# A change to a kernel

A Trainium2 kernel in raw Bass for eight cores. Each change is traced through the code before it is run; then its result is given, and at the end why.

## The inputs

The reference program's inputs, by name, type and shape, before any split over the cores:

~~~text
L0_attn_x: float32 [8, 4096, 1024]
L0_attn_W: float32 [1024, 1024]
L0_attn_b: float32 [1024]
L0_ffn_w1: float32 [4096, 1024]
L0_ffn_b1: float32 [4096]
L0_ffn_w2: float32 [1024, 4096]
L0_ffn_b2: float32 [1024]
L1_attn_Wk: float32 [1024, 1024]
L1_attn_Wv: float32 [1024, 1024]
L1_attn_Wo: float32 [1024, 1024]
L1_attn_freqs: float32 [1024]
L1_ffn_W_in: float32 [2040, 1024]
L1_ffn_b_in: float32 [2040]
L1_ffn_W_out: float32 [1024, 2040]
~~~

## The kernel

This version passes the check below. Parts that the changes do not touch are left out, as marked.

~~~python
import contextlib
import math
import numpy as np
import ml_dtypes
import concourse.bass as bass
import concourse.mybir as mybir
from concourse.bass_utils import run_bass_kernel_spmd
F32 = mybir.dt.float32
BF16 = mybir.dt.bfloat16
I32 = mybir.dt.int32
F8 = mybir.dt.float8e4
AF = mybir.ActivationFunctionType
ALU = mybir.AluOpType
AX = mybir.AxisListType
D = 1024
T = 4096
NKT = 8
NTT = 32
NCH = 8
TREE_DEPTH = 7
TREE_PAR = 8
N_NODES = 255
N_INNER = 127
NTILE = 2 * TREE_PAR
# ... lines 25 to 35 left out
def _tree_slots():
    src = np.full(NTILE * 128, -1, dtype=np.int64)
# ... lines 38 to 43 left out
def _tree_paths():
# ... lines 45 to 55 left out
            need[col, which] -= 1.0 if right else 0.0
            c = up
    return np.concatenate([inner, leaf], 1).astype(BF), need
_PATHS, _NEED = _tree_paths()
def _band_patch():
    Cm = np.zeros((128, 146), dtype=np.float32)
    for i in range(128):
        for w in range(146):
            delta = i - (w - 9)
            Cm[i, w] = -0.01 * (10.0 - min(abs(delta), 10.0))
    return Cm
def host_prep(inp):
    f32 = np.float32
# ... lines 69 to 75 stand in the diff
    c["b1_col"] = cont(inp["L0_ffn_b1"].astype(f32).reshape(32, 128).T)
    c["w2T"] = cont(inp["L0_ffn_w2"].astype(f32).T)
    c["b2_row"] = cont(inp["L0_ffn_b2"].astype(f32).reshape(1, 1024))
    c["WvT"] = cont(inp["L1_attn_Wv"].astype(f32).T)
    c["WoT"] = cont(inp["L1_attn_Wo"].astype(f32).T)
    c["fr_col"] = cont(inp["L1_attn_freqs"].astype(f32).reshape(8, 128).T)
    slot = _tree_slots()
    used = slot >= 0
    WinP = np.zeros((NTILE * 128, D), dtype=f32)
    binP = np.zeros(NTILE * 128, dtype=f32)
    WoutP = np.zeros((D, NTILE * 128), dtype=f32)
    WinP[used] = inp["L1_ffn_W_in"].astype(f32)[slot[used]]
    binP[used] = inp["L1_ffn_b_in"].astype(f32)[slot[used]]
    WoutP[:, used] = inp["L1_ffn_W_out"].astype(f32)[:, slot[used]]
    c["WinT"] = cont(WinP.T)
    c["bin_col"] = cont(binP.reshape(NTILE, 128).T)
    c["WoutT"] = cont(WoutP.T)
    c["identf"] = np.eye(128, dtype=f32)
    c["ident"] = np.eye(128, dtype=f32).astype(BF)
    c["eps_col"] = np.full((128, 1), 1e-5, dtype=f32)
    c["band"] = _band_patch()
    c["iota512_row"] = np.arange(512, dtype=f32).reshape(1, 512)
    c["paths"] = _PATHS
    c["need"] = _NEED
    c["halfpi"] = np.full((128, 1), HALF_PI, dtype=f32)
# ... lines 101 to 107 stand in the diff
    "fr_col": ([128, 8], F32), "WinT": ([1024, NTILE * 128], F32),
    "bin_col": ([128, NTILE], F32), "WoutT": ([NTILE * 128, 1024], F32),
    "identf": ([128, 128], F32), "ident": ([128, 128], BF16), "band": ([128, 146], F32),
    "eps_col": ([128, 1], F32),
    "iota512_row": ([1, 512], F32), "paths": ([128, 256], BF16),
    "need": ([128, 2], F32), "halfpi": ([128, 1], F32),
}
class Ctx:
    def __init__(self, nc, es, block):
        self.nc, self.es, self.block = nc, es, block
        self.t = {}
def _sb(a, b):
    return b * (b + 1) // 2 + a
# ... lines 121 to 130 left out
FILL = [_fill_order(s) for s in range(NCH)]
# ... lines 132 to 135 left out
def stage_attn(ctx, x_dram, xn_dram, e_dram, x1p_dram, s1_dram):
    nc, bl, es = ctx.nc, ctx.block, ctx.es
    base = (nc.sbuf_base + 31) // 32 * 32
    K = 1024
    def at(name, cols, dtype, off):
        return nc.alloc_sbuf_tensor_at("at_" + name, [128, cols], dtype, offset=base + off)
    fT = at("fT", NTT * 1024, BF16, 0)
    fC = at("fC", NCH * 4096, BF16, 64 * K)
    wn = at("wn", NKT * 1024, BF16, 128 * K)
# ... lines 145 to 157 left out
    ident = at("ident", 128, BF16, 198 * K + 2304)
# ... lines 159 to 161 left out
    zr = at("zr", 2 * 32, F32, 198 * K + 2880)
    zt = at("zt", 8, F32, 198 * K + 3136)
    inv = at("inv", 8, F32, 198 * K + 3168)
    bcol = at("bcol", 8, F32, 198 * K + 3200)
    epsc = at("epsc", 1, F32, 198 * K + 3232)
    band = at("band", 146, F32, 198 * K + 3264)
    zc = at("zc", 2 * 512, F32, 202 * K)
    a1 = at("a1", NTT, F32, 207 * K + 256)
    assert base + 207 * K + 768 <= nc.sbuf_usable_end - 32
    w1s = [at("w1s0", 4096, BF16, 120 * K), at("w1s1", 4096, BF16, 56 * K)]
    sg = at("sg", 2 * 2048, F8, 202 * K)
    w1n = at("w1n", 4096, BF16, 176 * K)
# ... lines 174 to 180 stand in the diff
        return es.enter_context(nc.semaphore("at_" + name))
    es_ps = contextlib.ExitStack()
    pfe = [es_ps.enter_context(nc.psum_tensor("at_fe%d" % b, [128, 1024], F32)) for b in range(2)]
    ptx = [es_ps.enter_context(nc.psum_tensor("at_tx%d" % b, [128, 512], F32)) for b in range(2)]
    ptf = [es_ps.enter_context(nc.psum_tensor("at_tf%d" % b, [128, 512], F32)) for b in range(2)]
    def bank(u):
        return pfe[(u % 4) // 2][:, (u % 2) * 512:(u % 2 + 1) * 512]
    def use_f(q, j):
        return 8 * q + 4 * _sb(0, q) + j
    def use_e(e, q):
        return 8 * (q + 1) + e
    ld_c, ld_id, ld_b2 = sem("ld_c"), sem("ld_id"), sem("ld_b2")
    ld_w = [sem("ld_w%d" % g) for g in range(4)]
    ld_x = [sem("ld_x%d" % b) for b in range(4)]
# ... lines 195 to 202 stand in the diff
    act_mr, act_x = sem("act_mr"), sem("act_x")
    dve_st, dve_ag, dve_rs, dve_n, dve_tx = sem("dve_st"), sem("dve_ag"), sem("dve_rs"), sem("dve_n"), sem("dve_tx")
    dve_mx, dve_cm, dve_ct, dve_nm, dve_dg = sem("dve_mx"), sem("dve_cm"), sem("dve_ct"), sem("dve_nm"), sem("dve_dg")
    dve_sub, dve_te = sem("dve_sub"), sem("dve_te")
    dve_inv, dve_o, dve_1, dve_0 = sem("dve_inv"), sem("dve_o"), sem("dve_1"), sem("dve_0")
    gp_0, gp_band, gp_b, gp_z, gp_zp = sem("gp_0"), sem("gp_band"), sem("gp_b"), sem("gp_z"), sem("gp_zp")
    ld_s = [[sem("ld_s%d%d" % (b, p)) for p in range(2)] for b in range(2)]
    st_s = [sem("st_s%d" % p) for p in range(2)]
    ld_n, act_s, dve_a, dve_a1 = sem("ld_n"), sem("act_s"), sem("dve_a"), sem("dve_a1")
    N_C = 3
    def xn_of(i):
        return (xn if i % 4 < 2 else xn2)[:, (i % 2) * D:(i % 2 + 1) * D]
    n_half = 2 * _sb(7, 7) + 2
    def e_half(a, q, r):
        return 2 * _sb(a, q) + r // 2
# ... lines 218 to 230 left out
    def sync_prog(sync):
        d = ctx.t
        sync.dma_start(out=ident[:], in_=d["d_ident"]).then_inc(ld_id, 16)
        for i in range(4):
            sync.dma_start(out=xt[:, i * D:(i + 1) * D], in_=x_dram[i * 128:(i + 1) * 128, :]).then_inc(ld_x[i], 16)
# ... lines 236 to 239 left out
        for q in range(NCH):
            if q + 1 < NCH:
                for s in range(4):
                    i = 4 * (q + 1) + s
                    sync.wait_ge(dve_n, i - 3)
                    sync.dma_start(out=xt[:, s * D:(s + 1) * D], in_=x_dram[i * 128:(i + 1) * 128, :]).then_inc(ld_x[s], 16)
# ... lines 246 to 248 left out
        for s in range(NCH):
            for pos, (t, turned) in enumerate(FILL[s]):
                g = 8 * s + pos
                a, b = min(s, t), max(s, t)
                for h in range(2):
                    n = 2 * _sb(a, b) + h
                    sync.wait_ge(st_e[n % 4], 16 * (n // 4 + 1))
                if g < 3:
                    sync.wait_ge(pe_e, 4 * _sb(g, 7) + 4)
                else:
                    sync.wait_ge(act_x, g - 2)
                sync.dma_start(out=ein[g % 3][:], in_=e_dram[_sb(a, b)]).then_inc(ld_e[g % 3], 16)
    bl.sync(sync_prog)
    def pool_prog(gpsimd):
        d = ctx.t
        gpsimd.memset(rm[:], -3.0e38).then_inc(gp_0, 1)
# ... lines 265 to 272 stand in the diff
            nonlocal n_zp
            g = 8 * s + pos
            t = FILL[s][pos][0]
            first = not any(not FILL[s][p][1] for p in range(pos))
            n = _n_plain(s) + sum(not FILL[s][p][1] for p in range(pos))
            c = zc[:, (s % 2) * 512:(s % 2 + 1) * 512]
            a = aT[s % 2][:, t * 2048:(t + 1) * 2048]
            gpsimd.wait_ge(act_x, g + 1)
            if first and s >= 2:
                gpsimd.wait_ge(pe_z, s - 1)
            if n:
                gpsimd.wait_ge(gp_z, n)
# ... lines 285 to 304 left out
        for q in range(NCH):
            for a in range(q + 1):
                for h in range(2):
                    n = 2 * _sb(a, q) + h
                    gpsimd.wait_ge(act_fe, use_e(2 * n + 1, q) + 1)
                    todo = [(r, bands(a, q, r)) for r in (2 * h, 2 * h + 1) if bands(a, q, r)]
                    for m, (r, (c0, w, b0)) in enumerate(todo):
# ... lines 312 to 316 left out
                            gpsimd.wait_ge(gp_band, n_b)
                    gpsimd.dma_start(out=e_dram[_sb(a, q)][:, h * 1024:(h + 1) * 1024],
                                     in_=est[:, (n % 4) * 1024:(n % 4 + 1) * 1024]).then_inc(st_e[n % 4], 16)
                    for p in range(2):
                        c = (n - 3 - 3 * p) // 6
                        if n == 6 * c + 3 + 3 * p and 0 <= c < 8:
                            if c >= 2:
                                gpsimd.wait_ge(act_s, 2 * (c - 2) + p + 1)
                            gpsimd.dma_start(out=w1s[c % 2][:, p * 2048:(p + 1) * 2048],
                                             in_=d["d_w1T"][:, (2 * c + p) * 2048:(2 * c + p + 1) * 2048]).then_inc(ld_s[c % 2][p], 16)
                    if q == NCH - 1 and a == 0 and h == 0:
                        for p in range(2):
# ... lines 329 to 359 stand in the diff
        for s in range(NCH):
            order = [(1.0, 3, 0)]
            for pos in range(8):
                if s + 1 < NCH and not FILL[s + 1][pos][1]:
                    order.append((3 * pos + 7.5, 0, pos))
            for r in range(4):
                order.append((8 * (r + 1) + 0.5, 1, r))
                if r:
                    order.append((8 * r + 4.5, 2, r))
                elif s:
                    order.append((4.5, 2, 0))
            for _, kind, n in sorted(order):
# ... lines 372 to 380 left out
    def pe_prog(tensor):
        def turn_x(i):
# ... lines 383 to 385 left out
            dst = ptx[i % 2].bitcast(BF16)
            for k in range(NKT):
                ins = tensor.transpose(dst[:, k * 128:(k + 1) * 128], xn_of(i)[:, k * 128:(k + 1) * 128], ident[:])
            ins.then_inc(pe_tx, 1)
        def turn_f(i):
# ... lines 391 to 393 left out
            dst = ptf[i % 2].bitcast(BF16)
            for j in range(NKT):
                ins = tensor.transpose(dst[:, j * 128:(j + 1) * 128],
                                       fC[:, q * 4096 + j * 512 + b * 128:q * 4096 + j * 512 + (b + 1) * 128], ident[:])
            ins.then_inc(pe_tf, 1)
        def turn_cm(q):
            if q == 1:
                tensor.wait_ge(ld_c, 16 * N_C)
            tensor.wait_ge(dve_cm, _sb(0, q))
# ... lines 403 to 414 left out
        def turn_a(s, pos, h):
            ri = _n_turned(s) + sum(FILL[s][p][1] for p in range(pos))
            u = 2 * ri + h
            if h == 0:
                tensor.wait_ge(act_x, 8 * s + pos + 1)
            if u >= 2:
                tensor.wait_ge(dve_te, u - 1)
            else:
                tensor.wait_ge(dve_ct, 6)
            dst = ptx[u % 2].bitcast(BF16)
            for b in range(2):
                for r in range(4):
                    c = (ri % 2) * 2048 + r * 512 + (2 * h + b) * 128
# ... lines 428 to 433 stand in the diff
            tensor.wait_ge(dve_tx, 4 * (q + 1))
            for j in range(NKT):
                u = use_f(q, j)
                if q == 0 and j % 2 == 0:
                    tensor.wait_ge(ld_w[j // 2], 16)
# ... lines 439 to 445 stand in the diff
                for i in range(2):
                    turn_x(4 * (q + 1) + i)
            tensor.wait_ge(act_fe, use_f(q, NKT - 1) + 1)
            for a in range(q + 1):
                for r in range(4):
                    n = 4 * a + r
                    e = 4 * _sb(a, q) + r
                    u = use_e(e, q)
                    tensor.wait_ge(act_fe, u - 3)
                    for k in range(NKT):
                        ins = tensor.matmul(bank(u), fC[:, a * 4096 + k * 512 + r * 128:a * 4096 + k * 512 + (r + 1) * 128],
                                            fC[:, q * 4096 + k * 512:q * 4096 + (k + 1) * 512],
                                            start=(k == 0), stop=(k == NKT - 1))
                    ins.then_inc(pe_e, 1)
                    if n < 4:
                        turn_f(4 * q + n)
                    if n < 2 and q + 1 < NCH:
                        turn_x(4 * (q + 1) + 2 + n)
                    if n == 2 and q >= 2:
                        turn_cm(q - 1)
                    if q == NCH - 1:
                        if n == 8:
# ... lines 468 to 486 stand in the diff
                        else:
                            tensor.wait_ge(act_x, 8 * s + pos + 1)
                    for n in range(2):
                        for b in range(4):
# ... lines 491 to 505 stand in the diff
                        else:
                            tensor.wait_ge(dve_inv, s)
                        for b in range(4):
                            ins = tensor.matmul(ptf[1][:, b:b + 1], zc[:, (s % 2) * 512 + b * 128:(s % 2) * 512 + (b + 1) * 128],
# ... lines 510 to 521 stand in the diff
            scalar.wait_ge(dve_ag, 2 * pair + 2)
            if pair >= 2:
                scalar.wait_ge(dve_rs, pair - 1)
            b = pair % 2
            v = st[:, b * 32:(b + 1) * 32].rearrange("p (i c) -> p i c", i=2)[:, :, 13]
            scalar.activation(out=sd[:, 2 * b:2 * b + 2], in_=v, func=AF.Sqrt, bias=epsc[:, 0:1]).then_inc(act_sq, 1)
        def copy_e(a, q, r):
            e = 4 * _sb(a, q) + r
            n = e // 2
            scalar.wait_ge(pe_e, e + 1)
            if n >= 4 and r % 2 == 0:
                scalar.wait_ge(st_e[n % 4], 16 * (n // 4))
                scalar.wait_ge(dve_mx, n - 3)
            o = (n % 4) * 1024 + (r % 2) * 512
            scalar.copy(out=est[:, o:o + 512], in_=bank(use_e(e, q))).then_inc(act_fe, 1)
# ... lines 537 to 553 left out
        def weigh(s, pos):
            g = 8 * s + pos
            t, turned = FILL[s][pos]
            if turned:
                ri = _n_turned(s) + sum(FILL[s][p][1] for p in range(pos))
# ... lines 559 to 573 left out
            else:
                np_ = _n_plain(s) + sum(not FILL[s][p][1] for p in range(pos))
# ... lines 576 to 579 left out
                elif s == 1:
                    scalar.wait_ge(pe_e, 4 * (_sb(7, 7) + 1))
# ... lines 582 to 589 left out
        for q in range(NCH):
            for j in range(NKT):
                u = use_f(q, j)
                scalar.wait_ge(pe_f, 8 * q + j + 1)
                scalar.activation(out=fC[:, q * 4096 + j * 512:q * 4096 + (j + 1) * 512], in_=bank(u), func=AF.Identity,
                                  bias=bcol[:, j:j + 1]).then_inc(act_fe, 1)
                if q + 1 < NCH and j in ((2, 5) if q == 0 else (0, 1)):
                    root(2 * (q + 1) + (j in (1, 5)))
            for a in range(q + 1):
                for r in range(4):
                    n = 4 * a + r
                    copy_e(a, q, r)
                    if n < 4:
                        copy_tf(4 * q + n)
                    if r % 2 == 1:
                        at_half = e_half(a, q, r)
                        for c in range(8):
                            for p in range(2):
                                if at_half == 6 * c + 12 + p:
                                    keep_s(c, p)
                            for p in range(2):
                                if at_half == 6 * c + 11 + p:
                                    sign1(c, p)
                    if q == NCH - 1:
# ... lines 614 to 620 stand in the diff
            for pos in range(8):
                weigh(s, pos)
    bl.scalar(act_prog)
    def dve_prog(vector):
        def stats(i):
            pair, w = i // 2, i % 2
            b = pair % 2
            c = st[:, b * 32 + w * 16:b * 32 + w * 16 + 16]
            vector.wait_ge(ld_x[i % 4], 16 * (i // 4 + 1))
            if w == 0 and pair >= 2:
                vector.wait_ge(act_sq, pair - 1)
            x = xt[:, (i % 4) * D:(i % 4 + 1) * D]
# ... lines 633 to 656 left out
        def maxima(a, q, h):
            n = 2 * _sb(a, q) + h
            e = est[:, (n % 4) * 1024:(n % 4 + 1) * 1024]
            vector.wait_ge(act_fe, use_e(2 * n + 1, q) + 1)
# ... lines 661 to 688 left out
        def shift(s):
            vector.wait_ge(dve_mx, 2 * _sb(s, 7) + 2)
# ... lines 691 to 710 left out
        def keep_a(s, pos):
            ri = _n_turned(s) + sum(FILL[s][p][1] for p in range(pos))
            t = FILL[s][pos][0]
            if s >= 2:
                vector.wait_ge(pe_c, 4 * (s - 1))
            elif s == 1:
                vector.wait_ge(pe_e, 4 * (_sb(7, 7) + 1))
# ... lines 718 to 729 left out
                vector.tensor_reduce(out=z, in_=zr[:, (s % 2) * 32:(s % 2 + 1) * 32].rearrange("p (r t) -> p r t", r=4)[:, :, s + 1:8],
                                     op=ALU.add, axis=AX.X).then_inc(dve_1, 1)
                n_1[0] += 1
                vector.wait_ge(dve_1, n_1[0])
                vector.tensor_add(out=z, in0=ptf[1][:, 0:4], in1=z).then_inc(dve_1, 1)
                n_1[0] += 1
                vector.wait_ge(dve_1, n_1[0])
                vector.reciprocal(out=inv[:, (s % 2) * 4:(s % 2 + 1) * 4], in_=z).then_inc(dve_inv, 1)
            else:
                vector.reciprocal(out=inv[:, (s % 2) * 4:(s % 2 + 1) * 4], in_=ptf[1][:, 0:4]).then_inc(dve_inv, 1)
        def rows(i):
            s, r = i // 4, i % 4
# ... lines 742 to 748 stand in the diff
            vector.wait_ge(ld_n, 16 * (c + 1))
            vector.tensor_reduce(out=a1[:, 4 * c + jj:4 * c + jj + 1], in_=w1n[:, jj * 1024:(jj + 1) * 1024], op=ALU.add,
                                 axis=AX.X, apply_absolute_value=True).then_inc(dve_a, 1)
        def item(s, pos):
            if FILL[s][pos][1]:
                keep_a(s, pos)
            else:
                less(s, pos)
        vector.memset(epsc[:], LN_EPS).then_inc(dve_0, 1)
        for i in range(4):
            stats(i)
        normalize(0)
# ... lines 761 to 765 left out
        for q in range(NCH):
# ... lines 767 to 771 left out
            for a in range(q + 1):
                for h in range(2):
                    n = 2 * a + h
                    maxima(a, q, h)
                    if n == 0 and q >= 2:
                        keep_cm(q - 1)
                    if q + 2 < NCH:
                        for i in range(4):
                            if n == (i // 2 if q == 0 else 2 * q - 2 + i):
                                stats(4 * (q + 2) + i)
                    if q == NCH - 1:
                        if n == 1:
# ... lines 784 to 790 stand in the diff
        spread(1)
        for s in range(NCH):
            if s == 0:
                keep_cm(7)
                shift(7)
            order = [(7.0, 2, 0)]
            for pos in range(8):
                order.append((3 * pos + 5.5, 0, pos))
            for r in range(3):
                order.append((8 * (r + 1) + 0.5, 1, r))
            for jj in range(4):
                order.append((3 * jj + 13.0, 3, jj))
            for _, kind, n in sorted(order):
# ... lines 804 to 819 left out
    ctx.at = dict(a1=a1, warm=warm, epsc=epsc, st_xT=st_xT, st_s=st_s, st_o=st_o, pe_t=pe_t, pe_c=pe_c, pe_mr=pe_mr, act_mr=act_mr,
                  dve_te=dve_te, dve_ct=dve_ct, dve_inv=dve_inv, dve_o=dve_o, dve_a=dve_a, dve_a1=dve_a1, gp_b=gp_b, gp_z=gp_z)
def place_fg(ctx):
    nc, es = ctx.nc, ctx.es
    base = (nc.sbuf_base + 31) // 32 * 32
    K = 1024
    t = {}
    def at(name, cols, dtype, off):
        t[name] = nc.alloc_sbuf_tensor_at("fg_" + name, [128, cols], dtype, offset=base + off)
    at("wout", NTILE * 1024, BF16, 128 * K)
    at("wo", NKT * 1024, BF16, 64 * K)
    at("msk", NTILE * 512, BF16, 80 * K)
    at("win", NKT * NTILE * 128, BF16, 32 * K)
# ... lines 833 to 836 left out
    at("rr", 2 * NKT * 512, BF16, 0)
# ... lines 838 to 847 left out
    off = 205 * K + 256
    for name, cols, dtype, size in (("ones", 512, BF16, 2), ("paths", 256, BF16, 2), ("binc", NTILE, F32, 4),
# ... lines 850 to 852 left out
        at(name, cols, dtype, off)
        off += (cols * size + 31) // 32 * 32
    assert base + off <= nc.sbuf_usable_end - 32
# ... lines 856 to 860 left out
def stage_ffn(ctx, xn_dram, x1p_dram, s1_dram, x1_dram, xn1_dram):
    nc, bl, es = ctx.nc, ctx.block, ctx.es
    base = (nc.sbuf_base + 31) // 32 * 32
    K = 1024
    fg, fg_sem = ctx.fg, ctx.fg_sem
    fg_wv, fg_win, fg_wout, fg_wo, fg_xn = fg["wv"], fg["win"], fg["wout"], fg["wo"], fg["xn"]
# ... lines 867 to 871 left out
    def at(name, cols, dtype, off):
        return nc.alloc_sbuf_tensor_at("ff_" + name, [128, cols], dtype, offset=base + off)
# ... lines 874 to 884 left out
    ident = at("ident", 128, BF16, 207 * K + 512)
# ... lines 886 to 890 left out
    a1, at_st_o, at_dve_o = att["a1"], att["st_o"], att["dve_o"]
    def hC(q):
        return hCs[q == 1]
    def sem(name):
        return es.enter_context(nc.semaphore("ff_" + name))
    es_ps = contextlib.ExitStack()
    po = [es_ps.enter_context(nc.psum_tensor("ff_po%d" % b, [128, 1024], F32)) for b in range(2)]
    ph = [es_ps.enter_context(nc.psum_tensor("ff_ph%d" % b, [128, 512], F32)) for b in range(2)]
    pt = [es_ps.enter_context(nc.psum_tensor("ff_pt%d" % b, [128, 512], F32)) for b in range(2)]
# ... lines 900 to 904 left out
    st_x = [sem("st_x%d" % b) for b in range(4)]
    st_n = [sem("st_n%d" % b) for b in range(2)]
    pe_a, pe_h, pe_o, pe_t = sem("pe_a"), sem("pe_h"), sem("pe_o"), sem("pe_t")
    act_s, act_h = sem("act_s"), sem("act_h")
    dve_0, dve_2, dve_a2 = sem("dve_0"), sem("dve_2"), sem("dve_a2")
    dve_o, dve_x, dve_b, dve_g = sem("dve_o"), sem("dve_x"), sem("dve_b"), sem("dve_g")
    dve_p, dve_i, dve_n, dve_t, act_q = sem("dve_p"), sem("dve_i"), sem("dve_n"), sem("dve_t"), sem("act_q")
    xn_src = xn_dram.rearrange("p (k t) -> p k t", k=NKT)
    xn1_out = xn1_dram.rearrange("p (k t) -> p k t", k=NKT)
    def sync_prog(sync):
        d = ctx.t
        def load_xc(q):
# ... lines 917 to 923 stand in the diff
                sync.wait_ge(st_n[b], 16 * 2 * (q + 1))
            sync.dma_start(out=fg_xn[:, q * 4096:(q + 1) * 4096].rearrange("p (k t) -> p k t", k=NKT),
                           in_=xn1_out[:, :, q * 512:(q + 1) * 512]).then_inc(fg_ldxn[q], 16)
        sync.dma_start(out=ident[:], in_=d["d_ident"]).then_inc(ld_c, 16)
        sync.dma_start(out=b1[:], in_=d["d_b1_col"]).then_inc(ld_c, 16)
        sync.wait_ge(att["st_xT"], 16 * NCH)
        sync.wait_ge(att["pe_t"], 2 * _n_turned(NCH))
        load_xc(0)
        for p in range(2):
            sync.wait_ge(att["st_s"][p], 16 * 8)
        sync.wait_ge(att["pe_c"], 4 * (NCH - 1))
        for c in range(8):
            sync.dma_start(out=sw1.bitcast(BF16)[:, c * 2048:(c + 1) * 2048], in_=s1_dram[c]).then_inc(ld_s1[c], 16)
        sync.wait_ge(att["dve_a"], 4 * NCH)
        sync.wait_ge(att["gp_z"], _n_plain(NCH))
        for i in range(4):
            load_x(i)
        sync.wait_ge(att["gp_b"], NTT)
        load_xc(1)
        sync.wait_ge(pe_h, NTT)
        load_xc(2)
        sync.wait_ge(pe_h, 2 * NTT)
        load_xc(3)
        for i in range(NTT + 1):
            if i >= 2:
                j = i - 2
                sync.wait_ge(dve_t, j + 1)
                sync.dma_start(out=xn1_out[:, :, j * 128:(j + 1) * 128],
                               in_=xs[:, (j % 2) * D:(j % 2 + 1) * D].rearrange("p (k t) -> p k t", k=NKT)).then_inc(st_n[j % 2], 16)
                if j + 4 < NTT:
                    sync.wait_ge(st_x[j % 4], 16 * (j // 4 + 1))
# ... lines 955 to 977 left out
    def pool_prog(gpsimd):
# ... lines 979 to 996 left out
        gpsimd.dma_start(out=fg_wout[:].rearrange("p (k n) -> p k n", k=NTILE),
# ... lines 998 to 1002 left out
    def pe_prog(tensor):
        def turn(i):
# ... lines 1005 to 1009 left out
            dst = pt[i % 2].bitcast(BF16)
            for k in range(NKT):
                ins = tensor.transpose(dst[:, k * 128:(k + 1) * 128],
                                       xnb[:, (i % 2) * D + k * 128:(i % 2) * D + (k + 1) * 128], ident[:])
# ... lines 1014 to 1032 left out
        def layer2(q):
            for s in range(4):
# ... lines 1035 to 1041 left out
                for n in range(2):
                    for j in range(NTT):
                        if s == 0 and n == 0 and (j == 0 or j >= NTT - 2):
                            tensor.wait_ge(act_h, NTT * q + max(j + 1, NTT - 2))
                        ins = tensor.matmul(po[i % 2][:, n * 512:(n + 1) * 512],
# ... lines 1047 to 1059 left out
                    ins.then_inc(pe_a, 1)
                if s or q == 1:
                    turn(i - 1)
        layer1(0)
        layer1(1)
        tensor.wait_ge(ld_c, 32)
        layer2(0)
        layer2(1)
        for q in range(2, NCH):
            layer1(q)
            layer2(q)
    bl.tensor(pe_prog)
    def act_prog(scalar):
# ... lines 1073 to 1080 stand in the diff
        def gelu(q, j):
            r = NTT * q + j
            scalar.wait_ge(pe_h, r + 1)
            if q >= 2 and j == 0:
                scalar.wait_ge(pe_o, 4 * q)
            scalar.activation(out=hC(q)[:, j * 512:(j + 1) * 512], in_=ph[r % 2][:], func=AF.Gelu,
                              scale=a1[:, j:j + 1], bias=b1[:, j:j + 1]).then_inc(act_h, 1)
        def root(i):
            c = st[:, (i % 2) * 16:(i % 2 + 1) * 16]
            scalar.wait_ge(dve_b, i + 1)
            scalar.activation(out=c[:, 14:15], in_=c[:, 13:14], func=AF.Sqrt, bias=epsc[:, 0:1]).then_inc(act_q, 1)
        def table(h):
            c = slice(h * 2048, (h + 1) * 2048)
# ... lines 1094 to 1132 left out
    def dve_prog(vector):
# ... lines 1134 to 1204 left out
        for i in range(NTT):
# ... lines 1206 to 1221 left out
            vector.tensor_mul(out=po[i % 2][:], in0=po[i % 2][:], in1=a2[:]).then_inc(dve_g, 1)
            vector.wait_ge(ld_x[i % 4], 16 * (i // 4 + 1))
            vector.wait_ge(dve_g, i + 1)
            vector.tensor_add(out=x, in0=po[i % 2][:], in1=x).then_inc(dve_o, 1)
# ... lines 1226 to 1236 left out
    ctx.ff = dict(xnb=xnb, xs=xs, pt1=pt[1], ident=ident, st_n=st_n, st_x=st_x, pe_o=pe_o, pe_t=pe_t, dve_o=dve_o, dve_n=dve_n,
                  dve_t=dve_t)
def stage_fg(ctx, xn1_dram, x1_dram, out_dram):
    nc, bl, es = ctx.nc, ctx.block, ctx.es
    fg, fg_sem, ff = ctx.fg, ctx.fg_sem, ctx.ff
    wv, wo, win, wout, xn = fg["wv"], fg["wo"], fg["win"], fg["wout"], fg["xn"]
# ... lines 1243 to 1245 left out
    msk, rr, xo = fg["msk"], fg["rr"], fg["xo"]
    def sem(name):
        return es.enter_context(nc.semaphore("fg_" + name))
    ps2 = es.enter_context(nc.psum_tensor("fg_ps2", [128, 512], F32))
    ps3 = es.enter_context(nc.psum_tensor("fg_ps3", [128, 512], F32))
    po = es.enter_context(nc.psum_tensor("fg_po", [128, 1024], F32))
    ps0 = es.enter_context(nc.psum_tensor("fg_ps0", [128, 512], F32))
    ps1 = es.enter_context(nc.psum_tensor("fg_ps1", [128, 512], F32))
    pm = es.enter_context(nc.psum_tensor("fg_pm", [128, 1024], F32))
# ... lines 1255 to 1262 left out
    dve_dec, dve_msk, dve_ev = sem("dve_dec"), sem("dve_msk"), sem("dve_ev")
    dve_p, dve_q, dve_s, dve_m, dve_r = sem("dve_p"), sem("dve_q"), sem("dve_s"), sem("dve_m"), sem("dve_r")
# ... lines 1265 to 1272 left out
    def sync_prog(sync):
# ... lines 1274 to 1281 left out
        for q in range(NCH):
            if 1 <= q < NCH - 1:
                sync.wait_ge(pe_l, NTILE * q)
# ... lines 1285 to 1287 left out
            for s in range(4):
                i = 4 * q + s
                sync.wait_ge(dve_ev, i + 1)
# ... lines 1291 to 1320 left out
    def pe_prog(tensor):
        def v_tiles(q, between=None):
# ... lines 1323 to 1326 left out
            for k in range(NKT):
                if k >= 4:
                    tensor.wait_ge(act_v, 8 * q + k - 3)
                elif q:
                    tensor.wait_ge(act_s, NTILE * (q - 1) + 12 + k + 1)
# ... lines 1332 to 1342 left out
        dst = ff["pt1"].bitcast(BF16)
        for k in range(NKT):
            ins = tensor.transpose(dst[:, k * 128:(k + 1) * 128], ff["xnb"][:, D + k * 128:D + (k + 1) * 128], ff["ident"][:])
        ins.then_inc(ff["pe_t"], 1)
        def logits(q, p):
            x0 = (q % 2) * NKT * 512
            for half in range(2):
# ... lines 1350 to 1352 left out
                if j >= 4:
                    tensor.wait_ge(act_s, NTILE * q + j - 3)
                else:
                    tensor.wait_ge(act_v, 8 * q + 4 + j + 1)
                for c in range(NKT):
                    ins = tensor.matmul(ps[j % 4][:], win[:, c * 2048 + j * 128:c * 2048 + (j + 1) * 128],
                                        xn[:, x0 + c * 512:x0 + (c + 1) * 512], start=(c == 0), stop=(c == NKT - 1))
                ins.then_inc(pe_l, 1)
        def ancestors(q, p):
            tensor.wait_ge(dve_dec, 8 * q + p + 1)
            for half in range(2):
                if p:
                    tensor.wait_ge(dve_msk, NTILE * q + 2 * (p - 1) + half + 1)
                elif q:
                    tensor.wait_ge(dve_ev, 4 * q)
                else:
# ... lines 1369 to 1374 stand in the diff
            for p in range(1, TREE_PAR):
                logits(q, p)
                ancestors(q, p - 1)
            if q + 1 < NCH:
                v_tiles(q + 1, lambda: ancestors(q, TREE_PAR - 1))
            else:
                ancestors(q, TREE_PAR - 1)
            if q == 0:
                tensor.wait_ge(ld_wout, 16)
                tensor.wait_ge(ld_wo, 16)
# ... lines 1385 to 1406 stand in the diff
        def v_evict(q):
            for k in range(NKT):
                scalar.wait_ge(pe_v, 8 * q + k + 1)
                if q and k % 2 == 0:
                    scalar.wait_ge(dve_q, 4 * (q - 1) + k // 2 + 1)
                scalar.copy(out=vv[:, k * 512:(k + 1) * 512], in_=ps[k % 4][:]).then_inc(act_v, 1)
        v_evict(0)
        for q in range(NCH):
            for j in range(NTILE):
                if j % 2 == 0:
                    scalar.wait_ge(dve_dec, 8 * q + j // 2 + 1)
                else:
                    scalar.wait_ge(pe_l, NTILE * q + j + 1)
                if j >= 4:
                    scalar.wait_ge(dve_msk, NTILE * q + j - 3)
                elif q:
                    scalar.wait_ge(dve_msk, NTILE * (q - 1) + 12 + j + 1)
# ... lines 1424 to 1430 left out
    def dve_prog(vector):
        def rotor_turn(q, h):
# ... lines 1433 to 1435 left out
            if n:
                vector.wait_ge(dve_r, n)
            vector.tensor_mul(out=prod[:, 0:1024], in0=vv[:, c0:c0 + 1024], in1=cosu[:, c0:c0 + 1024]).then_inc(dve_p, 1)
            vector.tensor_mul(out=prod[:, 1024:2048], in0=vv[:, c0:c0 + 1024], in1=sinu[:, c0:c0 + 1024]).then_inc(dve_q, 1)
        def rotor_sum(q, h, half):
# ... lines 1441 to 1446 left out
            src, dst = prod[:, half * 1024:(half + 1) * 1024], sums[:, half * 1024:(half + 1) * 1024]
            vector.wait_ge(dve_p if half == 0 else dve_q, n + 1)
            for k in range(2):
                col = 8 * half + 2 * h + k
                vector.tensor_tensor_scan(out=dst[:, k * 512:(k + 1) * 512], data0=ones[:],
                                          data1=src[:, k * 512:(k + 1) * 512], initial=carry[:, col:col + 1],
                                          op0=ALU.mult, op1=ALU.add).then_inc(dve_s, 1)
        def rotor_back(q, h):
# ... lines 1455 to 1461 left out
            r0 = (q % 2) * NKT * 512
# ... lines 1463 to 1465 left out
            vector.tensor_add(out=rr[:, r0 + c0:r0 + c0 + 1024], in0=pp, in1=qq).then_inc(dve_r, 1)
# ... lines 1467 to 1471 left out
        def evict(i):
# ... lines 1473 to 1475 left out
            vector.tensor_add(out=xo[:, s * D:(s + 1) * D], in0=(po if s % 2 == 0 else pm)[:],
                              in1=xo[:, s * D:(s + 1) * D]).then_inc(dve_ev, 1)
        def masks(q, p):
            for half in range(2):
                j = 2 * p + half
                vector.wait_ge(pe_m, NTILE * q + j + 1)
                vector.wait_ge(act_s, NTILE * q + j + 1)
                vector.scalar_tensor_tensor(out=msk[:, j * 512:(j + 1) * 512], in0=pm[:, half * 512:(half + 1) * 512],
# ... lines 1484 to 1491 left out
        for q in range(NCH):
            for p in range(TREE_PAR):
                vector.wait_ge(pe_l, NTILE * q + 2 * p + 1)
                if p >= 2:
                    vector.wait_ge(pe_m, NTILE * q + 2 * (p - 2) + 2)
                elif q:
                    vector.wait_ge(pe_m, NTILE * (q - 1) + 2 * (6 + p) + 2)
# ... lines 1499 to 1523 left out
IN_NAMES = ["Wn", "w1T", "w1N", "w2T", "WvT", "WoT", "WinT", "WoutT", "ident", "identf", "eps_col", "b_col", "b1_col", "fr_col",
# ... lines 1525 to 1554 left out
def kernel(**inputs):
# ... lines 1556 to 1560 left out
    return np.stack([np.asarray(res.results[i]["out"]).astype(np.float32) for i in range(8)], axis=0)
~~~

## The check

Each version is built for the chip and then run in the instruction-level simulator with its race detector on. The run must end, and the outputs must be finite and agree with the reference within bounds. A version can fail by a data race, a semaphore race, a deadlock, NaN or inf, wrong values, a read of memory that it has not written, or a refusal by the build. The simulator fills memory that was never written with NaN and refuses most reads of bytes that still belong to an earlier tile.

## Change 1, to the kernel above

~~~diff
--- before.py
+++ after.py
@@ -69,7 +69,7 @@
     cont = np.ascontiguousarray
     c = {}
     _ = inp["L1_attn_Wk"]
-    c["Wn"] = cont(inp["L0_attn_W"].astype(f32))
+    c["Wn"] = cont(inp["L0_attn_W"].astype(f32).reshape(8, 128, 4, 256).transpose(1, 2, 0, 3).reshape(128, 8192))
     c["b_col"] = cont(inp["L0_attn_b"].astype(f32).reshape(8, 128).T)
     c["w1T"] = cont(inp["L0_ffn_w1"].astype(f32).reshape(8, 512, 8, 128).transpose(3, 0, 2, 1).reshape(128, 8 * 4096))
     c["w1N"] = cont(inp["L0_ffn_w1"].astype(f32).reshape(8, 4, 128, 1024).transpose(2, 0, 1, 3).reshape(128, 8 * 4096))
@@ -101,7 +101,7 @@
     per_core = [{"x": cont(inp["L0_attn_x"].astype(f32)[i])} for i in range(8)]
     return c, per_core
 CONST_SPECS = {
-    "Wn": ([1024, 1024], F32), "b_col": ([128, 8], F32),
+    "Wn": ([128, 8192], F32), "b_col": ([128, 8], F32),
     "w1T": ([128, 8 * 4096], F32), "w1N": ([128, 8 * 4096], F32), "b1_col": ([128, 32], F32),
     "w2T": ([4096, 1024], F32), "b2_row": ([1, 1024], F32),
     "WvT": ([1024, 1024], F32), "WoT": ([1024, 1024], F32),
@@ -174,7 +174,7 @@
     aT = [at("aT0", 8 * 2048, BF16, 128 * K), at("aT1", 8 * 2048, BF16, 96 * K)]
     a16 = at("a16", 2 * 2048, BF16, 164 * K)
     ein = [at("ein%d" % b, 2048, F32, (64 + 8 * b) * K) for b in range(3)]
-    xr = at("xr", 2 * D, F32, 88 * K)
+    xrs = [at("xr%d" % b, D, F32, off) for b, off in enumerate((88 * K, 92 * K, 184 * K))]
     b2bc = at("b2bc", D, F32, 172 * K)
     zp = at("zp", 1024, F32, 188 * K)
     def sem(name):
@@ -195,8 +195,8 @@
     st_xT = sem("st_xT")
     st_e = [sem("st_e%d" % b) for b in range(4)]
     ld_e = [sem("ld_e%d" % b) for b in range(3)]
-    ld_r = [sem("ld_r%d" % b) for b in range(2)]
-    st_o = [sem("st_o%d" % b) for b in range(2)]
+    ld_r = [sem("ld_r%d" % b) for b in range(3)]
+    st_o = [sem("st_o%d" % b) for b in range(3)]
     pe_tx, pe_f, pe_tf, pe_e, pe_ct = sem("pe_tx"), sem("pe_f"), sem("pe_tf"), sem("pe_e"), sem("pe_ct")
     pe_mr, pe_t, pe_z, pe_c = sem("pe_mr"), sem("pe_t"), sem("pe_z"), sem("pe_c")
     act_sq, act_fe, act_tf = sem("act_sq"), sem("act_fe"), sem("act_tf")
@@ -265,8 +265,7 @@
         gpsimd.memset(onesf[:], 1.0).then_inc(gp_0, 1)
         gpsimd.wait_ge(ld_x[1], 16)
         for g in range(4):
-            gpsimd.dma_start(out=wn[:].rearrange("p (k n) -> p k n", k=NKT)[:, :, g * 256:(g + 1) * 256],
-                             in_=d["d_Wn"].rearrange("(k p) n -> p k n", p=128)[:, :, g * 256:(g + 1) * 256]).then_inc(ld_w[g], 16)
+            gpsimd.dma_start(out=wn[:, g * 2048:(g + 1) * 2048], in_=d["d_Wn"][:, g * 2048:(g + 1) * 2048]).then_inc(ld_w[g], 16)
         n_b = 0
         n_zp = 0
         def total(s, pos):
@@ -329,31 +328,31 @@
                             gpsimd.wait_ge(st_s[p], 16 * 8)
                     if q == NCH - 1:
                         for pos in range(8):
-                            if 2 * a + h == (11 + 3 * pos) // 2 - 2 * (pos == 7) and not FILL[0][pos][1]:
+                            if 2 * a + h == min((13 + 3 * pos) // 2, 15) and not FILL[0][pos][1]:
                                 total(0, pos)
         for b in range(4):
             gpsimd.wait_ge(st_e[b], 16 * n_half // 4)
         gpsimd.wait_ge(dve_mx, n_half)
         gpsimd.dma_start(out=b2bc[:], in_=d["d_b2_row"][0:1, :].partition_broadcast(128)).then_inc(ld_b2, 16)
         def load_r(i):
-            gpsimd.dma_start(out=xr[:, (i % 2) * D:(i % 2 + 1) * D], in_=x_dram[i * 128:(i + 1) * 128, :]).then_inc(ld_r[i % 2], 16)
+            gpsimd.dma_start(out=xrs[i % 3][:], in_=x_dram[i * 128:(i + 1) * 128, :]).then_inc(ld_r[i % 3], 16)
         def add_b2(i):
-            gpsimd.wait_ge(ld_r[i % 2], 16 * (i // 2 + 1))
-            r = xr[:, (i % 2) * D:(i % 2 + 1) * D]
+            gpsimd.wait_ge(ld_r[i % 3], 16 * (i // 3 + 1))
+            r = xrs[i % 3][:]
             gpsimd.tensor_add(out=r, in0=r, in1=b2bc[:]).then_inc(gp_b, 1)
         def row(i):
             gpsimd.wait_ge(dve_o, i + 1)
             gpsimd.dma_start(out=x1p_dram[i * 128:(i + 1) * 128, :],
-                             in_=xr[:, (i % 2) * D:(i % 2 + 1) * D]).then_inc(st_o[i % 2], 16)
-            if i and i + 1 < NTT:
-                gpsimd.wait_ge(st_o[(i + 1) % 2], 16 * ((i + 1) // 2))
-                load_r(i + 1)
+                             in_=xrs[i % 3][:]).then_inc(st_o[i % 3], 16)
+            if i and i + 2 < NTT:
+                gpsimd.wait_ge(st_o[(i - 1) % 3], 16 * ((i - 1) // 3 + 1))
+                load_r(i + 2)
         def load_n(c):
             if c:
                 gpsimd.wait_ge(dve_a, 4 * c)
             gpsimd.dma_start(out=w1n[:], in_=d["d_w1N"][:, c * 4096:(c + 1) * 4096]).then_inc(ld_n, 16)
-        load_r(0)
-        load_r(1)
+        for i in range(3):
+            load_r(i)
         gpsimd.wait_ge(ld_b2, 16)
         add_b2(0)
         add_b2(1)
@@ -428,6 +427,8 @@
                     ins = tensor.transpose(dst[:, b * 512 + r * 128:b * 512 + (r + 1) * 128], a16[:, c:c + 128], ident[:])
             ins.then_inc(pe_t, 1)
         tensor.wait_ge(ld_id, 16)
+        for _ in range(80):
+            tensor.matmul(pfe[0][:, 0:128], ident[:], ident[:], start=True, stop=True)
         for i in range(4):
             turn_x(i)
         for q in range(NCH):
@@ -439,7 +440,8 @@
                 if u >= 4:
                     tensor.wait_ge(act_fe, u - 3)
                 for k in range(NKT):
-                    ins = tensor.matmul(bank(u), wn[:, k * 1024 + j * 128:k * 1024 + (j + 1) * 128],
+                    o = (j // 2) * 2048 + k * 256 + (j % 2) * 128
+                    ins = tensor.matmul(bank(u), wn[:, o:o + 128],
                                         xT[:, k * 512:(k + 1) * 512], start=(k == 0), stop=(k == NKT - 1))
                 ins.then_inc(pe_f, 1)
             if q + 1 < NCH:
@@ -468,19 +470,19 @@
                             spread_m(0)
                         for pos in range(8):
                             for h in range(2):
-                                if FILL[0][pos][1] and n == 10 + 3 * pos + h - (pos == 7):
+                                if FILL[0][pos][1] and n == 12 + 3 * pos + h:
                                     turn_a(0, pos, h)
         for s in range(NCH):
             for r in range(4):
                 i = 4 * s + r
-                if i == 0:
-                    tensor.wait_ge(act_fe, 8 * NCH + 4 * (_sb(7, 7) + 1))
-                if i >= 2:
+                if i < 2:
+                    tensor.wait_ge(act_fe, 8 * NCH + 4 * (_sb(7, 7) + 1) - 2 * (1 - i))
+                else:
                     tensor.wait_ge(dve_o, i - 1)
-                for t in range(NCH):
-                    seg = 8 * r + t
+                for pos in range(NCH):
+                    t = FILL[s][pos][0]
+                    seg = 8 * r + pos
                     if r == 0:
-                        pos = [p for p in range(8) if FILL[s][p][0] == t][0]
                         if FILL[s][pos][1]:
                             ri = _n_turned(s) + sum(FILL[s][p][1] for p in range(pos))
                             tensor.wait_ge(dve_te, 2 * ri + 2)
@@ -491,15 +493,15 @@
                             ins = tensor.matmul(pfe[i % 2][:, n * 512:(n + 1) * 512],
                                                 aT[s % 2][:, t * 2048 + b * 512 + r * 128:t * 2048 + b * 512 + (r + 1) * 128],
                                                 fT[:, (4 * t + b) * 1024 + n * 512:(4 * t + b) * 1024 + (n + 1) * 512],
-                                                start=(t == 0 and b == 0), stop=(t == NCH - 1 and b == 3))
-                    if t == NCH - 1:
+                                                start=(pos == 0 and b == 0), stop=(pos == NCH - 1 and b == 3))
+                    if pos == NCH - 1:
                         ins.then_inc(pe_c, 1)
-                    if seg == 0 and s == 0:
+                    if seg == 1 and s == 0:
                         tensor.wait_ge(dve_te, 2 * _n_turned(1))
                         turn_cm(7)
-                    if seg == 0 and s + 1 < NCH:
+                    if seg == (2 if s == 0 else 0) and s + 1 < NCH:
                         spread_m(s + 1)
-                    if seg == 5:
+                    if seg == (7 if s in (0, NCH - 1) else 6):
                         tensor.wait_ge(gp_z, _n_plain(s + 1))
                         if s == 0:
                             tensor.wait_ge(act_tf, NTT)
@@ -510,12 +512,12 @@
                                                 onesf[:, 0:1], start=True, stop=True)
                         ins.then_inc(pe_z, 1)
                     if s + 1 < NCH:
-                        for pos in range(8):
+                        for nxt in range(8):
                             for h in range(2):
-                                if FILL[s + 1][pos][1] and seg == 4 + 3 * pos + h:
-                                    if s == 0 and pos == 0 and h == 0:
+                                if FILL[s + 1][nxt][1] and seg == 4 + 3 * nxt + h:
+                                    if s == 0 and nxt == 0 and h == 0:
                                         tensor.wait_ge(dve_ct, 7)
-                                    turn_a(s + 1, pos, h)
+                                    turn_a(s + 1, nxt, h)
     bl.tensor(pe_prog)
     def act_prog(scalar):
         def root(pair):
@@ -614,7 +616,7 @@
                         if n == 8:
                             keep_m(0)
                         for pos in range(8):
-                            if n == 9 + 3 * pos - (pos == 7):
+                            if n == (9 + 3 * pos if FILL[0][pos][1] else 31):
                                 weigh(0, pos)
         for s in range(1, NCH):
             keep_m(s)
@@ -742,7 +744,7 @@
             vector.wait_ge(pe_c, i + 1)
             vector.wait_ge(gp_b, i + 1)
             vector.wait_ge(dve_inv, s + 1)
-            x = xr[:, (i % 2) * D:(i % 2 + 1) * D]
+            x = xrs[i % 3][:]
             vector.scalar_tensor_tensor(out=x, in0=pfe[i % 2][:], scalar=inv[:, (s % 2) * 4 + r:(s % 2) * 4 + r + 1],
                                         in1=x, op0=ALU.mult, op1=ALU.add).then_inc(dve_o, 1)
         def size1(c, jj):
@@ -784,7 +786,7 @@
                             shift(0)
                             spread(0)
                         for pos in range(8):
-                            if n == (11 + 3 * pos) // 2 - 2 * (pos == 7):
+                            if n == min((13 + 3 * pos) // 2, 15):
                                 item(0, pos)
                         if h == 1 and 0 < a < 7:
                             shift(a)
@@ -917,7 +919,7 @@
             sync.dma_start(out=xc[:, (q % 2) * 4096:(q % 2 + 1) * 4096].rearrange("p (k t) -> p k t", k=NKT),
                            in_=xn_src[:, :, q * 512:(q + 1) * 512]).then_inc(ld_xc[q % 2], 16)
         def load_x(i):
-            sync.wait_ge(at_st_o[i % 2], 16 * (i // 2 + 1))
+            sync.wait_ge(at_st_o[i % 3], 16 * (i // 3 + 1))
             sync.dma_start(out=xo[:, (i % 4) * D:(i % 4 + 1) * D], in_=x1p_dram[i * 128:(i + 1) * 128, :]).then_inc(ld_x[i % 4], 16)
         def load_xn1(q):
             for b in range(2):
@@ -1073,8 +1075,8 @@
         def sign2(j):
             scalar.wait_ge(ld_w2[j // 4], 16)
             if j == 24:
-                for b in range(2):
-                    scalar.wait_ge(at_st_o[b], 16 * NTT // 2)
+                for i in range(NTT - 3, NTT):
+                    scalar.wait_ge(at_st_o[i % 3], 16 * (i // 3 + 1))
             o = j % 16 * 1024
             scalar.activation(out=sw2[:, j * 1024:(j + 1) * 1024], in_=wst[:, o:o + 1024], func=AF.Sign,
                               saturate=False).then_inc(act_s, 1)
@@ -1369,6 +1371,18 @@
                     tensor.wait_ge(ff["dve_t"], NTT)
                 tensor.matmul(pm[:, half * 512:(half + 1) * 512], paths[:, half * 128:(half + 1) * 128],
                               dec[:, (p % 2) * 512:(p % 2 + 1) * 512], start=True, stop=True).then_inc(pe_m, 1)
+        def from_tree(q, s, n):
+            for j in range(NTILE):
+                tensor.matmul((po if s % 2 == 0 else pm)[:, n * 512:(n + 1) * 512],
+                              msk[:, j * 512 + s * 128:j * 512 + (s + 1) * 128],
+                              wout[:, j * 1024 + n * 512:j * 1024 + (n + 1) * 512], start=(j == 0), stop=False)
+        def from_memory(q, s, n):
+            r0 = (q % 2) * NKT * 512
+            for k in range(NKT):
+                ins = tensor.matmul((po if s % 2 == 0 else pm)[:, n * 512:(n + 1) * 512],
+                                    rr[:, r0 + k * 512 + s * 128:r0 + k * 512 + (s + 1) * 128],
+                                    wo[:, k * 1024 + n * 512:k * 1024 + (n + 1) * 512], start=False, stop=(k == NKT - 1))
+            return ins
         tensor.wait_ge(ld_const, 16 * N_CONST)
         for q in range(NCH):
             logits(q, 0)
@@ -1385,22 +1399,21 @@
                 tensor.wait_ge(ff["dve_o"], NTT)
             tensor.wait_ge(dve_msk, NTILE * (q + 1))
             for s in range(4):
-                i = 4 * q + s
-                if i >= 2:
-                    tensor.wait_ge(dve_ev, i - 1)
-                dst = po if s % 2 == 0 else pm
-                for n in range(2):
-                    for j in range(NTILE):
-                        tensor.matmul(dst[:, n * 512:(n + 1) * 512],
-                                      msk[:, j * 512 + s * 128:j * 512 + (s + 1) * 128],
-                                      wout[:, j * 1024 + n * 512:j * 1024 + (n + 1) * 512], start=(j == 0), stop=False)
-                    if s == 0 and n == 0:
-                        tensor.wait_ge(dve_r, 4 * (q + 1))
-                    r0 = (q % 2) * NKT * 512
-                    for k in range(NKT):
-                        ins = tensor.matmul(dst[:, n * 512:(n + 1) * 512],
-                                            rr[:, r0 + k * 512 + s * 128:r0 + k * 512 + (s + 1) * 128],
-                                            wo[:, k * 1024 + n * 512:k * 1024 + (n + 1) * 512], start=False, stop=(k == NKT - 1))
+                if q == 0 and s < 2:
+                    if s == 0:
+                        for n in range(4):
+                            from_tree(0, n // 2, n % 2)
+                        tensor.wait_ge(dve_r, 4)
+                    for n in range(2):
+                        ins = from_memory(0, s, n)
+                else:
+                    if 4 * q + s >= 2:
+                        tensor.wait_ge(dve_ev, 4 * q + s - 1)
+                    for n in range(2):
+                        from_tree(q, s, n)
+                        if s == 0 and n == 0:
+                            tensor.wait_ge(dve_r, 4 * (q + 1))
+                        ins = from_memory(q, s, n)
                 ins.then_inc(pe_o, 1)
     bl.tensor(pe_prog)
     def act_prog(scalar):
~~~

### Trace

1. The diff, hunk by hunk.
- `Wn` host layout and spec change to [128, 8192].
- `xr` (two slots, 88K) becomes `xrs` at 88K, 92K and 184K. `ld_r` and `st_o` go from two to three.
- Pool loads `wn` in four contiguous pieces.
- Pool `total(0,pos)` moves later. `load_r`, `add_b2` and `row` go modulo 3.
- PE gets 80 matmuls into `pfe[0]` and new `wn` offsets. `turn_a(0,..)` moves later.
- The context matmul runs in `pos` order. The `act_fe` wait is split. `turn_cm(7)`, `spread_m` and the `pe_z` group move.
- ACT `weigh(0,pos)` and DVE `item(0,pos)` move. DVE `rows` uses `xrs`.
- The FFN stage's `load_x` and `sign2` wait on three `st_o`.
- The last stage splits its output matmuls into `from_tree` and `from_memory`.

2. Weights. `reshape(8,128,4,256).transpose(1,2,0,3)` gives partition p and column g*2048 + k*256 + n. PE uses `o = (j // 2) * 2048 + k * 256 + (j % 2) * 128`. For j=0, k=0 this is 0. For j=3, k=5 it is 2048+1280+128, which is column 384 of W. For j=7, k=7 it is 6144+1792+128=8064. Piece g=j//2 is guarded by `ld_w[j // 2]`. The fp32 to bf16 cast stays on the Pool queue, where the Trainium skill's DMA page places casts. The values match.

3. Warm-up matmuls. Does anything else hold `pfe[0]`? `tensor.wait_ge(ld_id, 16)` precedes them, and the first u=0 group is on the same engine with `start=(k == 0)`. The skill's TensorE page has matmuls complete in program order. ACT reads the bank only after `pe_f`. Harmless.

4. Last q of attention, s=0. For s=0 only t=0 can be plain. FILL is left out; `turn_a` at `n == 12 + 3 * pos + h` reaches pos 6 (30, 31) but not pos 7 (33), so the schedule presumes the plain entry at pos 7. On that basis ACT weighs pos 0 at n=9, pos 6 at 27 and pos 7 at 31. PE turns pos 0 at 12 and 13. DVE takes it at half 6 (tiles 12, 13), pos 3 at half 11, and pos 6 and 7 at half 15. Is there a cycle? For pos 3, PE at n=21 needs `dve_te` 5, which is item 2 at half 9 (tiles through 19), already issued. For pos 6, PE at n=30 needs item 5 at half 14, tiles 28 and 29. ACT's copy into half 15 needs only `dve_mx` through local half 11. No cycle.

5. The split `act_fe` wait: 8*8+4*36=208. For i=0 the value is 206, so uses 0 to 205 are evacuated. Uses 206 and 207 have u%4 = 2 and 3, both in `pfe[1]`, while i=0 writes `pfe[0]`. i=1 waits for 208. The bank conflict is excluded by that number. `copy_tf` of the last chunk precedes those copies in ACT's queue.

6. Context loop. `start=(pos == 0 and b == 0)` starts each 512-column bank once, and `stop` is at pos 7. Renaming the inner loop variable to `nxt` preserves `pos`. At s=0 `turn_cm(7)` is at seg 1, `spread_m(1)` at seg 2 and `turn_a(1,0,0)` at seg 4: the order is kept. `pe_z` at seg 7 precedes `turn_a(1,1,0)` in the same seg. DVE has item(1,0) at 5.5, kind 2 at 7.0, item(1,1) at 8.5, which agrees. For middle s, seg 6 is before 7.0. At s=7 nothing is turned afterwards. No inversion appears.

7. `xrs` inside attention. Initial loads are 0, 1, 2. `row(1)` waits `st_o[0]` ≥ 16 and loads 3. `row(10)` waits `st_o[0]` ≥ 64 (stores 0, 3, 6, 9) and loads 12. `row(29)` waits `st_o[1]` ≥ 160 and loads 31. `add_b2(i)` waits `ld_r[i % 3]` at i//3+1. Slots agree among `load_r`, `add_b2`, `rows` and `row`. Bytes: 184K to 188K lies between `w1n` (176K to 184K) and `zp` (188K). The earlier tenants of that range are in left-out lines; the `st_e` and `dve_mx` waits come before `load_r`.

8. Who takes 184K to 188K next? The last rows in `xrs[2]` are 2, 5, ..., 29. In the FFN stage `sync_prog` waits `att["dve_a"]` ≥ 32 (`w1n` consumed) and `att["gp_z"]` ≥ `_n_plain(NCH)` (Pool totals done, so `zp` is free), then at once calls `load_x(0..3)` into `xo`, four slots of 4 KiB. The address of `xo` is left out. Those two waits match a 16 KiB tile covering `w1n` and `zp`. `load_xc` fits directly below: slot 0 behind `pe_t` (`a16`, 164K to 172K) and slot 1 behind `gp_b` (`b2bc`, 172K to 176K). A tile that touches both `w1n` and `zp` must contain 184K to 188K, the gap that was by then idle in the old version.

9. Is that gap now released before `load_x`? Its only new-slot wait is `at_st_o[i % 3], 16 * (i // 3 + 1)`. For i=0 to 3 this asks `st_o[0]`≥16, `st_o[1]`≥16, `st_o[2]`≥16, `st_o[0]`≥32: the stores of rows 0 to 3. Row 29's store raises `st_o[2]` to 160. `dve_a` 32 comes from `size1` at position 22.0 of s=7, after row 29 on DVE (16.5), so DVE's write is covered. The Pool store is not: `gpsimd.dma_start(out=x1p_dram[...], in_=xrs[i % 3][:])` for i=29 is merely issued after `dve_o` 30. `gp_z` completes in iteration s=6, earlier still. Nothing in Sync's chain waits for that store's read of `xrs[2]`. The skill's DMA page leaves the completion semaphore as the only ordering between DMAs.

10. Does another wait close it? `sign2` waits for stores 29, 30 and 31 at `j == 24`, but on ACT, and it guards `sw2`. Pool's final `st_o` wait, at `row(29)`, is for row 28. `load_xc(1)` with `gp_b` NTT comes after `load_x`. The old slots at 88K and 92K remain covered by `sign2`; the third slot has no counterpart on Sync.

11. Last stage. For q=0 `from_tree(0, n // 2, n % 2)` fills `po` and `pm`, four banks with `start=(j == 0)`; `from_memory` closes each with `start=False`. Both banks of `pm` are overwritten after `dve_msk` 16, when the masks have read them. Later q waits `dve_ev` 4q+s-1. `dve_r` 4 precedes the reads of `rr`. Sums are unchanged.

12. Weighing. Weights, banks and schedules close. What remains is the third `xrs` slot: row 29's store reads 184K to 188K while `load_x` writes `xo` there with no common wait. The placement of `xo` is inferred from its guards, so some doubt remains. The forecast is a data race between two DMAs on SBUF.

Verdict before the run: it fails with a data race (chance of passing: 36 in 100).

### Result

The version failed with a data race.

~~~text
RaceCondition: Single-core race (core 0)
WRITE(ff_xo_9065) without proper synchronization with prior op READ(at_xr2_84) that updates at_st_o2 to 160, but this WRITE only waited on at_st_o2 >= 144. Both are SDMA packets (numbered per (queue, engine) ring, over the whole run, in the order their producers registered them): prior is packets on SWDGE queue 0 (qPoolDynamic) engines 0,1,2,3,4,5,6,7,8,9,10,11,12,13,14,15 (#161 on engine 0); current is packets on HWDGE queue of SP (qSPDynamicHW) engines 0,1,2,3,4,5,6,7,8,9,10,11,12,13,14,15 (#121 on engine 0): different DMA queues, and nothing but a waited semaphore orders packets across queu [cut]
Prior Instruction I-1114 :  PL DMACopy out=[dt.float32@x1p_h_set+3801088:[[1024, 128], [1, 1024]]] in=[dt.float32@at_xr2_84_set:[[1024, 128], [1, 1024]]] queue=qPoolDynamic mode=Copy oob_is_err=True cce_op=AluOpType.bypass single_packet=False ant_dge_precooked=False  update:S[at_st_o2]+=16
Current Instruction I-9100 :  SP DMACopy out=[dt.float32@ff_xo_9065_set+2048:[[4096, 128], [1, 1024]]] in=[dt.float32@x1p_h_set+262144:[[1024, 128], [1, 1024]]] queue=qSPDynamicHW mode=Copy oob_is_err=True cce_op=AluOpType.bypass single_packet=False ant_dge_precooked=True  update:S[ff_ld_x2]+=16
~~~

## Trying a fix

Step 9 found it. READ(at_xr2) with at_st_o2 160 is the store of row 29; the WRITE is load_x(2), offset 2048, slot 2 of xo. Its bound 144 is row 26's store. Sync needs 160 before load_x(2). The message is cut after "across queu".

~~~diff
--- before.py
+++ after.py
@@ -939,4 +939,5 @@
         sync.wait_ge(att["dve_a"], 4 * NCH)
         sync.wait_ge(att["gp_z"], _n_plain(NCH))
+        sync.wait_ge(at_st_o[29 % 3], 16 * (29 // 3 + 1))
         for i in range(4):
             load_x(i)
~~~

The third slot stores rows 2 to 29, ten in all, so 160 is reachable and is its last count. Row 29's store needs only attention work and nothing that Sync issues after this wait, so no cycle follows. All four slots of xo are then written after that read. The remaining risk is a hidden conflict on 184K to 188K with a tile in left-out lines, or another fault masked by this race. Chance of passing: 86 in 100.

The patched version passed the check.

The run confirms that the wait for 160 clears the race and brings no deadlock; the patched version was not run on a chip. It cures the fault but orders slightly more than needed: placed before the loop, it also holds `load_x(0)` and `load_x(1)`, which write other slots of `xo`, and so gives up their overlap with row 29's store. The three-slot rotation stays whole. The printed lines show no other place to mend.

## Why change 1 failed

The rule is on the Trainium skill's DMA page: between DMAs on different queues a wait on the earlier one's full completion count, made directly or through a chain of waits, gives the order, and the order of issue is no substitute. Within one ring, one queue of one DMA engine, a later packet's write does come after an earlier packet's read; here the store is on Pool's queue and the load on SP's.

In the earlier kernel `xr` lay at 88K to 96K, and `sign2` waited for both `at_st_o` at 256. The changed `sign2` still waits for rows 29 to 31, but on ACT, and no wait printed on Sync before `load_x(2)` depends on it. On a chip the 128 rows of `x1p_dram` that `row(29)` stores could receive `load_x(2)` data; not run there.

The trace in hindsight. Steps 8 to 10 decided it: the slot at 184K, row 29's store, and no Sync wait for it. Two steps need a correction. Step 9 makes the completion semaphore the only ordering between DMAs, which leaves out the order of a later write after an earlier read within one ring; that order does not reach these two queues. Step 4 says the copy into half 15 "needs only `dve_mx` through local half 11"; `copy_e` also waits `pe_e` and `st_e[n % 4]`. Step 8 inferred the place of `xo`; the result settles that its slot 2 meets `xrs[2]`. Step 8's places for the `load_xc` slots and "idle in the old version", step 4's `FILL` and step 10's account of what `sign2` covers rest on left-out lines. Step 9 gave the direct wait of 16 and did not work out the inherited 144; its conclusion stands, and the patched version passed with the wait that it found missing.

To carry over. When a rotating buffer gains a slot at a new address, find the next stage's tile over those bytes and check that its loader is ordered after the slot's last store has read it: across queues, by a wait for that store's completion, direct or through other waits. A wait for an early store, or for the compute that fed the last one, does not cover it.
